# A change to a kernel

A Trainium2 kernel in raw Bass. Each change is traced through the code before it is run; then its result is given, and at the end why.

## The inputs

The reference program's inputs, by name, type and shape:

~~~text
L0_attn_x: float32 [2, 1024, 128]
L0_attn_in_proj_w: float32 [512, 128]
L0_attn_conv_w: float32 [256, 1, 4]
L0_attn_conv_b: float32 [256]
L0_attn_x_proj_w: float32 [96, 256]
L0_attn_dt_proj_w: float32 [256, 64]
L0_attn_dt_proj_b: float32 [256]
L0_attn_A_log: float32 [256, 16]
L0_attn_Dp: float32 [256]
L0_attn_out_proj_w: float32 [128, 256]
L0_ffn_weight: float32 [128, 128]
L0_ffn_bias: float32 [128]
L1_attn_A_log: float32 [16]
L1_attn_B: float32 [16, 128]
L1_attn_C: float32 [128, 16]
L1_attn_D: float32 [128]
L1_attn_W_delta: float32 [128, 128]
L1_attn_b_delta: float32 [128]
L1_ffn_Wr: float32 [128, 8]
L1_ffn_norm_w: float32 [8, 128]
L1_ffn_Wg: float32 [8, 128, 256]
L1_ffn_Wu: float32 [8, 128, 256]
L1_ffn_Wd: float32 [8, 256, 128]
L1_ffn_f_norm: float32 [128]
L1_ffn_fWg: float32 [128, 64]
L1_ffn_fWu: float32 [128, 64]
L1_ffn_fWd: float32 [64, 128]
~~~

## The kernel

This version passes the check below. Parts that the changes do not touch are left out, as marked.

~~~python
from contextlib import ExitStack
import concourse.bass as bass
from concourse import mybir
F32 = mybir.dt.float32
F32R = mybir.dt.float32r
F16 = mybir.dt.float16
BF16 = mybir.dt.bfloat16
F8 = mybir.dt.float8e4
U32 = mybir.dt.uint32
ALU = mybir.AluOpType
ACT = mybir.ActivationFunctionType
AX = mybir.AxisListType
P = 128
BATCH, LENGTH = 2, 1024
TOKENS = BATCH * LENGTH
CHUNK = 512
BLOCKS = CHUNK // P
CHUNKS = TOKENS // CHUNK
PER_BATCH = LENGTH // CHUNK
HALVES = 2
INNER = HALVES * P
STATE = 16
RANK = 64
TAPS = 4
EXPERTS = 8
HIDDEN = 256
SIDE = 64
CAPACITY = 512
LN_EPS = 1e-5
RMS_EPS = 1e-6
UNITS = HALVES * STATE
STEPS = CHUNKS * UNITS
RING = 3
DRIVES = 6
PRODUCTS = 7
NONE = frozenset()
FOURTH = frozenset(range(1, UNITS, 4))
THIRD = frozenset(range(2, UNITS, 3))
ODD = frozenset(range(1, UNITS, 2))
PAIRED = (NONE, NONE, NONE, NONE)
QUARTER = frozenset(range(3, UNITS, 4))
MULTIPLIED = (QUARTER, QUARTER, THIRD, ODD)
ROWS = 4
GROUP = 2
NETS = EXPERTS + 1
EXP_LN = "natural_log_exp_and_others"
GELU = "gelu_and_others"
SILU = "silu_and_others"
PARAMS = {
# ... lines 50 to 59 left out
PARAM_COLS = _n
FIRST_COLS = AT["out_proj"][0]
STEP = tuple(k / HALVES for k in range(UNITS))
PLACES = {
# ... lines 64 to 77 left out
    "tensor": {
# ... lines 79 to 93 left out
        "finish 3": (-11.3131, -10.6667, -10.1818, -9.5354, -7.9192, -7.596, -6.9495, -6.7879, -6.1414, -5.9798, -5.8182, -5.6566, -5.4949, -5.3333, -5.1717, -5.0101, -4.6869, -4.3636, -4.202, -4.0404, -3.7172, -3.3939, -3.2323, -2.9091, -2.5859, -2.4242, -2.101, -1.9394, -1.1313, -0.9697, -0.6465, -0.4848),
        "tail 2": (6.9495, 7.1111, 8.8889, 9.5354, 9.697, 11.1515, 11.4747, 12.1212, 12.4444, 12.9293, 13.2525, 13.7374, 14.2222, 14.3838, 16, 16.1616),
        "gate 2": (14.5455, 14.7071, 15.6768, 16.4848, 16.9697, 17.6162, 18.101, 19.0707, 19.2323, 19.7172, 20.3636, 20.6869, 21.6566, 21.8182, 22.6263, 22.7879, 23.7576),
        "up 2": (15.1919, 15.8384, 16.3232, 17.1313, 17.4545, 18.2626, 18.7475, 19.3939, 19.8788, 20.202, 21.1717, 21.3333, 22.1414, 22.303, 23.1111, 23.2727, 23.596),
        "tail 3": (0.6465, 0.8081, 1.9394, 2.4242, 2.5859, 3.5556, 4.0404, 4.8485, 5.4949, 6.4646, 6.9495, 8.0808, 8.404, 8.5657, 9.8586, 10.0202),
        "down 2": (17.2929, 17.7778, 18.9091, 20.5253, 21.0101, 21.9798, 23.4343, 23.9192, 24.2424),
        "gate 3": (8.7273, 8.8889, 9.0505, 9.2121, 10.6667, 10.8283, 10.9899, 11.1515, 12.1212, 12.4444, 12.6061, 13.5758, 13.7374, 13.899, 15.0303, 15.1919, 15.3535),
        "up 3": (9.3737, 9.5354, 9.697, 10.1818, 10.3434, 10.5051, 11.3131, 11.798, 11.9596, 12.2828, 13.0909, 13.2525, 14.0606, 14.3838, 14.5455, 14.7071, 15.5152),
        "down 3": (11.4747, 11.6364, 12.7677, 12.9293, 13.4141, 14.2222, 14.8687, 15.6768, 15.8384),
    },
    "scalar": {
        "pre 0": (0, 1.0127, 1.2152, 1.6203, 2.0253, 2.6329, 2.8354, 3.038, 3.2405),
        "split": (0.2025, 0.4051, 0.6076, 0.8101, 1.4177, 1.8228, 2.2278, 2.4304),
        "step 0": (3.443, 3.6456, 3.8481, 5.0633, 5.2658, 5.6709, 5.8734, 6.481, 6.6835, 7.0886, 7.2911, 7.4937, 7.6962, 7.8987, 8.1013, 8.3038, 8.5063, 8.7089, 8.9114, 9.1139, 9.3165, 9.9241, 10.1266, 10.3291, 10.5316, 10.7342, 10.9367, 11.1392, 11.3418, 11.5443, 11.7468, 11.9494),
        "pre 1": (-11.9494, -11.7468, -11.5443, -11.3418, -11.1392, -10.5316, -9.9241, -9.7215, -9.1139),
# ... lines 109 to 152 left out
    "vector": {
# ... lines 154 to 177 left out
        "fin 1": (31.2982, 31.8596),
        "gated 3": (0.1404, 5.7544),
        "join 2": (21.4737, 21.8947, 22.3158, 22.5965, 23.1579, 23.4386, 23.7193, 24.2807, 24.4211, 24.5614, 25.1228, 25.2632, 25.6842, 25.8246, 26.1053, 26.386, 26.9474),
        "tail 3": (6.1754, 6.4561, 6.7368, 6.8772, 7.5789, 7.8596, 8, 8.8421, 9.4035, 9.9649, 10.2456, 10.6667, 11.0877, 11.3684, 11.6491, 12.4912),
        "accum 2": (23.0175, 23.2982, 24.1404, 24.7018, 24.9825, 25.5439, 26.5263, 26.807, 27.2281),
        "fin 2": (27.5088, 27.7895),
        "join 3": (11.9298, 12.0702, 12.2105, 12.3509, 12.6316, 12.7719, 13.0526, 13.193, 13.4737, 13.614, 14.0351, 14.3158, 14.4561, 14.7368, 15.0175, 15.1579, 15.2982),
        "accum 3": (12.9123, 13.3333, 13.7544, 13.8947, 14.1754, 14.5965, 14.8772, 15.4386, 15.5789),
        "fin 3": (15.7193, 15.8596),
    },
}
class Marks:
    def __init__(self, sem, names):
        self.sem, self.names = sem, names.split()
        assert len(set(self.names)) == len(self.names)
    def done(self, c, name):
        return c * len(self.names) + self.names.index(name) + 1
def build(nc, x_t, params, w_gate, w_up, w_down, bc_dram, out):
    with ExitStack() as ctx:
        def sb(name, shape, dt=F32):
            return ctx.enter_context(nc.sbuf_tensor(name, shape, dt))
        def bank(name):
            return ctx.enter_context(nc.psum_tensor(name, [P, 512], F32))
        def sem(name):
            return ctx.enter_context(nc.semaphore(name))
        par = sb("par", [P, PARAM_COLS])
        def par_of(name):
            a, w = AT[name]
            return par[:, a:a + w]
# ... lines 207 to 215 left out
        w_in = {k: [sb(f"{k}{part}", [P, EXPERTS, HIDDEN], F32R) for part in range(2)] for k in ("wg", "wu")}
        wd = sb("wd", [P, EXPERTS, 2, P])
# ... lines 218 to 226 left out
        before = sb("before", [P, P], BF16)
# ... lines 228 to 232 left out
        hidden = sb("hidden", [P, 2, 2, CHUNK])
        sp_relu = sb("sp_relu", [P, HALVES, CHUNK])
        acc = sb("acc", [P, BLOCKS, P])
        result = acc
# ... lines 237 to 258 left out
        rstd = sb("rstd", [P, BLOCKS])
# ... lines 260 to 277 left out
        hn_parts = [sb(f"hn_part{part}", [P, CHUNK], F32R) for part in range(2)]
# ... lines 279 to 294 left out
        late = sb("late", [P, BLOCKS, EXPERTS])
        kept = sb("kept", [P, BLOCKS])
        weight0 = sb("weight0", [P, BLOCKS, EXPERTS])
        net_weight = sb("net_weight", [P, BLOCKS, NETS])
# ... lines 299 to 301 left out
        stats4 = sb("stats4", [P, BLOCKS, 6])
        moments4 = sb("moments4", [P, BLOCKS, 2])
        var_log4 = sb("var_log4", [P, BLOCKS])
        rstd4 = sb("rstd4", [P, BLOCKS])
        shift4 = sb("shift4", [P, BLOCKS])
        ps_y = bank("ps_y")
        ps_state = [bank(f"ps_state{i}") for i in range(RING)]
        ps_tail = bank("ps_tail")
        ps_net = [bank("ps_net0"), bank("ps_net1")]
        ps_acc = bank("ps_acc")
        LAST = CHUNKS - 1
        def pre_bank(c, k):
            return (*ps_net, ps_tail, ps_acc, *ps_state)[k] if c == 0 else ps_net[k % 2]
        def banks_of(c):
            return [*ps_net, *ps_state] if c == LAST else ps_net
        def net_place(e, kind, f):
            return 4 * e + 2 * (kind == "wu") + f if e < EXPERTS else 4 * e + (kind == "wu")
        def net_bank(c, e, kind, f):
            banks = banks_of(c)
            return banks[net_place(e, kind, f) % len(banks)]
        def out_bank(c, e):
            return ps_y if c == LAST and e % 2 else ps_acc
        loaded_first = sem("loaded_first")
        loaded_x = [sem(f"loaded_x{c}") for c in range(CHUNKS)]
        loaded_rest = sem("loaded_rest")
        loaded_gate = sem("loaded_gate")
        loaded_up = sem("loaded_up")
        loaded_down = sem("loaded_down")
        stored = sem("stored")
# ... lines 331 to 360 left out
        tail_dve = Marks(sem("tail_dve"), "st1 mo1 sh1 r2 st2 mo2 sh2 rest drive scan keep st3 mo3 sh3 vr msq inv "
                         "lo lg top cen tot tinv probs sort where wf p1 p2 picked late over kept w0 w wsum xw red psum pbef")
        tail_pool = Marks(sem("tail_pool"), "bias")
        l1_pool = Marks(sem("l1_pool"), "b sp")
        l1_dve = Marks(sem("l1_dve"), "b sp")
        gate_pe = sem("gate_pe")
        gelu_act = sem("gelu_act")
        up_pe = sem("up_pe")
        hidden_dve = sem("hidden_dve")
        down_pe = sem("down_pe")
        acc_dve = sem("acc_dve")
        fin_act = Marks(sem("fin_act"), "l rstd result")
        fin_dve = Marks(sem("fin_dve"), "st mo sh")
        def after(eng, marks, c, name):
            eng.wait_ge(marks.sem, marks.done(c, name))
        def delta_made(eng, c, h):
            if c == 0:
                after(eng, first_dve, 0, f"delta{h}")
            else:
                after(eng, delta_pool, c - 1, f"delta{h}")
        def l1_made(eng, c):
            if c == LAST:
                after(eng, l1_dve, 0, "sp")
            else:
                after(eng, l1_pool, c, "sp")
        def tokens(c):
            return c // PER_BATCH, c % PER_BATCH * CHUNK
        def block_of(ap, j):
            return ap[:, j * P:(j + 1) * P]
        def multiplied(g):
            return g % UNITS in MULTIPLIED[g // UNITS]
        def absorbed(g):
            return g % UNITS + 1 in PAIRED[g // UNITS]
        def count(which, g):
            return sum(map(which, range(g + 1)))
        def by_pool(g):
            return multiplied(g)
        def by_vector(g):
            return not multiplied(g)
        def summed(g):
            return not absorbed(g)
        def paired(g):
            return g % UNITS in PAIRED[g // UNITS]
        def made(eng, g):
            if multiplied(g):
                eng.wait_ge(product_pool, count(by_pool, g))
            else:
                eng.wait_ge(product_dve, count(by_vector, g))
        def added(eng, g):
            if absorbed(g):
                eng.wait_ge(pair_pool, count(paired, g + 1))
            else:
                eng.wait_ge(y_pe, count(summed, g))
        def carried(eng, g):
            which = by_pool if multiplied(g) else by_vector
            eng.wait_ge(carry_pool if multiplied(g) else carry_dve,
                        sum(which(i) for i in range(g + 1) if i // UNITS % PER_BATCH == 0))
        def blocks_of(ap):
            return ap.rearrange("p (j d) -> p j d", j=BLOCKS)
        def run(engine, **parts):
            places = PLACES[engine]
            order = sorted((STATE * c + at, c, i, k) for i, kind in enumerate(parts)
                           for c in range(1 if kind == "split" else CHUNKS)
                           for k, at in enumerate(places[f"{kind} {c}" if f"{kind} {c}" in places else kind]))
            for i in range(len(parts)):
                mine = [(c, k) for _, c, j, k in order if j == i]
                assert mine == sorted(mine)
            kinds = list(parts.values())
            for _, c, i, k in order:
                kinds[i](c, k)
        block = ctx.enter_context(nc.Block())
        @block.sync
        def _(sp):
            sp.dma_start(par[:, 0:FIRST_COLS], params[:, 0:FIRST_COLS]).then_inc(loaded_first, 16)
            for c in range(CHUNKS):
                b, t0 = tokens(c)
                sp.dma_start(x_in[:, b, TAPS - 1 + t0:TAPS - 1 + t0 + CHUNK],
                             x_t[:, c * CHUNK:(c + 1) * CHUNK]).then_inc(loaded_x[c], 16)
                if c == 0:
                    sp.dma_start(par[:, FIRST_COLS:], params[:, FIRST_COLS:]).then_inc(loaded_rest, 16)
            sp.dma_start(w_loaded["wg"], w_gate).then_inc(loaded_gate, 16)
            sp.dma_start(w_loaded["wu"], w_up).then_inc(loaded_up, 16)
            sp.dma_start(wd[:], w_down).then_inc(loaded_down, 16)
            def pair(m, ring, arrived, row, used):
                c, r = divmod(m, UNITS // 2)
                n = 2 * r % STATE
                if m >= ROWS:
                    for g in (2 * (m - ROWS), 2 * (m - ROWS) + 1):
                        used(sp, g)
                if r == 0:
                    sp.wait_ge(rows_out, 16 * (c + 1))
                sp.dma_start(ring[:, m % ROWS, :, :],
                             bc_dram[c % 2, None, row + n:row + n + 2, :].broadcast_to([P, 2, CHUNK])).then_inc(arrived[m % ROWS], 16)
            def driven(eng, g):
                eng.wait_ge(drive_pool, g + 1)
            def pre(c, k):
                if k == 4:
                    after(sp, pre_act, c, "low")
                    if c >= 2:
                        for i in range(ROWS):
                            sp.wait_ge(b_in[i], 16 * (UNITS // 2 // ROWS) * (c - 1))
                            sp.wait_ge(c_in[i], 16 * (UNITS // 2 // ROWS) * (c - 1))
                    sp.dma_start(bc_dram[c % 2], low[RANK:RANK + 2 * STATE, :]).then_inc(rows_out, 16)
            def step(c, k):
                g = c * UNITS + k
                if g == 0:
                    for m in range(ROWS - 1):
                        pair(m, b_row, b_in, 0, driven)
                        if m < ROWS - 2:
                            pair(m, c_row, c_in, STATE, made)
                if g % 2 == 0:
                    if g // 2 + ROWS - 2 < STEPS // 2:
                        pair(g // 2 + ROWS - 2, c_row, c_in, STATE, made)
                    if g // 2 + ROWS - 1 < STEPS // 2:
                        pair(g // 2 + ROWS - 1, b_row, b_in, 0, driven)
            def fin(c, k):
                after(sp, fin_act, c, "result")
                sp.dma_start(out[c * CHUNK:(c + 1) * CHUNK, :].rearrange("(j t) d -> t j d", j=BLOCKS),
                             result[:, :, :]).then_inc(stored, 16)
            run("sync", pre=pre, step=step, fin=fin)
            sp.wait_ge(stored, 16 * CHUNKS)
        @block.tensor
        def _(pe):
            mm, turn = nc.tensor.matmul, nc.tensor.transpose
            def setup():
                after(pe, setup_dve, 0, "diag")
                for h in range(HALVES):
                    for k in range(TAPS):
                        last = mm(block_of((ps_y, ps_acc)[h][:, :], k), in_x[:, h, :], conv_diag[:, h, k, :], start=True, stop=True)
                    last.then_inc(setup_pe.sem, 1)
            def pre(c, k):
# ... lines 492 to 496 left out
                if k < 2:
# ... lines 498 to 502 left out
                    if c > 2 and k == 0:
                        pe.wait_ge(gelu_act, 2 * NETS * (c - 2))
                        pe.wait_ge(hidden_dve, 2 * NETS * (c - 2))
                    pe.wait_ge(loaded_x[c], 16)
                    for tap in range(TAPS):
# ... lines 508 to 524 left out
            def finish(c, k):
                g = c * UNITS + k
                h, n = divmod(k, STATE)
                if n == 0:
# ... lines 529 to 531 left out
                    else:
                        pe.wait_ge(gated_dve, c * HALVES + h)
                    mm(ps_y[:, :], skip_diag[:, h, :], u[:, c % 2, h, :], start=True, stop=False).then_inc(skip_pe, 1)
                if absorbed(g):
                    return
                if paired(g):
                    pe.wait_ge(pair_pool, count(paired, g))
                else:
                    made(pe, g)
                mm(ps_y[:, :], ident, product[:, g % PRODUCTS, :], start=False, stop=(n == STATE - 1)).then_inc(y_pe, 1)
            def tail(c, k):
                q = c % 2
# ... lines 544 to 571 left out
                if k == 6:
                    after(pe, tail_act, c, "x2t")
                    mm(ps_tail[:, :], par_of("l1_delta"), x2_t[:, :], start=True, stop=True).then_inc(tail_pe.sem, 1)
                if k == 7:
                    after(pe, tail_act, c, "relu")
                    mm(ps_tail[0:STATE, :], par_of("l1_b"), x2_t[:, :], start=True, stop=True).then_inc(tail_pe.sem, 1)
                if k == 8:
                    after(pe, tail_act, c, "bx")
                    l1_made(pe, c)
                    mm(ps_tail[0:STATE, :], mean_w[:, :], l1_sp[:, :], start=True, stop=True).then_inc(tail_pe.sem, 1)
                if k == 9:
                    after(pe, tail_act, c, "decay")
# ... lines 584 to 608 left out
                        mm(o, before[:, :], picked[:, j, :], start=True, stop=False)
                        for i in range(j):
                            mm(o, ones[:, :], picked[:, i, :], start=False, stop=False)
                        last = mm(o, ones[:, :], picked_before[:, :], start=False, stop=True)
                    last.then_inc(tail_pe.sem, 1)
            def room(c, e, kind, f):
                place = net_place(e, kind, f) - len(banks_of(c))
                if place < 0:
                    return
                was, i = divmod(place, 4)
                m = NETS * c + was
                if i < 2:
                    pe.wait_ge(gelu_act, 2 * m + i + 1)
                else:
                    pe.wait_ge(hidden_dve, 2 * m + i - 1)
            def layer_in(c, kind, e, f):
                for i, (wp, hp) in enumerate(((0, 0), (0, 1), (1, 0))):
                    last = mm(net_bank(c, e, kind, f)[:, :], w_in[kind][wp][:, e, f * P:(f + 1) * P], hn_parts[hp][:, :],
                              start=(i == 0), stop=(i == 2))
                return last
            def gate(c, i):
                e, f = divmod(i, 2)
                if i == 0:
                    after(pe, tail_act, c, "hi")
                    after(pe, tail_dve, c, "lo")
                    if c + 2 < CHUNKS:
                        after(pe, pre_act, c + 2, "relu1")
                    if c == 0:
                        pe.wait_ge(split_dve, 2 * EXPERTS)
                        after(pe, setup_dve, 0, "side_u")
                        pe.wait_ge(loaded_down, 16)
                    if c:
                        pe.wait_ge(hidden_dve, 2 * NETS * c)
                        pe.wait_ge(gelu_act, 2 * NETS * c)
                room(c, e, "wg", f)
                if e == EXPERTS:
                    mm(net_bank(c, e, "wg", 0)[0:SIDE, :], side_g[:, :], hn_t[:, :], start=True, stop=True).then_inc(gate_pe, 2)
                else:
                    layer_in(c, "wg", e, f).then_inc(gate_pe, 1)
            def up(c, i):
                e, f = divmod(i, 2)
                if i == 0:
                    pe.wait_ge(gate_pe, 2 * NETS * c + 2)
                room(c, e, "wu", f)
                if e == EXPERTS:
                    mm(net_bank(c, e, "wu", 0)[0:SIDE, :], side_u[:, :], hn_t[:, :], start=True, stop=True).then_inc(up_pe, 2)
                else:
                    layer_in(c, "wu", e, f).then_inc(up_pe, 1)
            def down(c, e):
                m = NETS * c + e
                pe.wait_ge(hidden_dve, 2 * m + 2)
                if e == 0:
                    if c:
                        pe.wait_ge(acc_dve, NETS * c)
                elif c < LAST or e > 1:
                    pe.wait_ge(acc_dve, m - (c == LAST))
                for j in range(BLOCKS):
                    for f in range(2 if e < EXPERTS else 1):
                        if e < EXPERTS:
                            last = mm(block_of(out_bank(c, e)[:, :], j), hidden[:, m % 2, f, j * P:(j + 1) * P], wd[:, e, f, :],
                                      start=(f == 0), stop=(f == 1))
                        else:
                            last = mm(block_of(out_bank(c, e)[:, :], j), hidden[0:SIDE, m % 2, 0, j * P:(j + 1) * P],
                                      par_of("side_d")[0:SIDE, :], start=True, stop=True)
                last.then_inc(down_pe, 1)
            setup()
            run("tensor", pre=pre, finish=finish, tail=tail, gate=gate, up=up, down=down)
        @block.scalar
        def _(act):
            table = [None]
            def use(name):
                if table[0] != name:
                    nc.scalar.preload_act_table_set(name)
                    table[0] = name
            def do(marks, out_, in_, func, **kw):
                nc.scalar.activation(out_, in_, func, **kw).then_inc(marks.sem, 1)
            def copy(marks, out_, in_, **kw):
                nc.scalar.copy(out_, in_, **kw).then_inc(marks.sem, 1)
            def setup():
                use(EXP_LN)
                act.wait_ge(loaded_first, 16)
                act.wait_ge(pool_const, 3)
                do(setup_act, decay_rate[:, :, :], par_of("a_log").rearrange("p (h n) -> p h n", h=HALVES), ACT.Exp)
                act.wait_ge(loaded_rest, 16)
                do(setup_act, l1_rate[:, :], par_of("l1_a_log")[0:STATE, :], ACT.Exp)
                for h in range(HALVES):
                    after(act, setup_pe, 0, f"conv{h}")
                    copy(setup_act, conv_proj[:, h, :, :], (ps_y, ps_acc)[h][:, :].rearrange("p (k d) -> p k d", k=TAPS))
# ... lines 697 to 738 left out
            def split(c, e):
                for kind, loaded in (("wg", loaded_gate), ("wu", loaded_up)):
                    act.wait_ge(loaded, 16)
                    nc.scalar.mul(w_in[kind][0][:, e, :], w_loaded[kind][:, e, :],
                                  par_of("norm_w")[:, e:e + 1]).then_inc(split_act, 1)
            def step(c, k):
                g = c * UNITS + k
# ... lines 746 to 761 left out
            def rsqrt(marks, c, log, log_name, in_, eps_, out_):
                do(marks, log, in_, ACT.Ln, bias=eps_)
                after(act, marks, c, log_name)
                do(marks, out_, log, ACT.Exp, scale=-0.5)
            def normalise(marks, out_, of, scales, shifts):
                for j in range(BLOCKS):
                    last = nc.scalar.activation(out_[:, j, :], of(j), ACT.Identity,
                                                bias=shifts[:, j:j + 1], scale=scales[:, j:j + 1])
                last.then_inc(marks.sem, 1)
            def tail(c, k):
# ... lines 772 to 826 left out
                if k == 13:
                    after(act, tail_pe, c, "hnt")
                    if c:
                        act.wait_ge(gate_pe, 2 * NETS * c)
                        act.wait_ge(up_pe, 2 * NETS * c)
                    copy(tail_act, hn_t[:, :], ps_tail[:, :])
                    copy(tail_act, hn_parts[0][:, :], ps_tail[:, :])
# ... lines 834 to 837 left out
                if k == 16:
                    after(act, tail_dve, c, "xw")
                    if c:
                        act.wait_ge(stored, 16 * c)
                    for j in range(BLOCKS):
                        last = nc.scalar.mul(acc[:, j, :], x3[:, j, :], x_weight[:, j:j + 1])
                    last.then_inc(tail_act.sem, 1)
            def gate(c, i):
                e, f = divmod(i, 2)
                m = NETS * c + e
                rows, inc = (P, 1) if e < EXPERTS else (SIDE, 2)
                use(GELU)
                act.wait_ge(gate_pe, 2 * m + f + inc)
                if m >= GROUP:
                    act.wait_ge(hidden_dve, 2 * (m - GROUP) + 2)
                nc.scalar.activation(gelu[0:rows, m % GROUP, f, :], net_bank(c, e, "wg", f)[0:rows, :], ACT.Gelu).then_inc(gelu_act, inc)
            def fin(c, k):
                if k == 0:
                    use(EXP_LN)
                    after(act, fin_dve, c, "mo")
                    rsqrt(fin_act, c, var_log4[:, :], "l", moments4[:, :, 1], eps[:, 0:1], rstd4[:, :])
                if k == 1:
                    after(act, fin_dve, c, "sh")
                    normalise(fin_act, result, lambda j: acc[:, j, :], rstd4, shift4)
            setup()
            run("scalar", pre=pre, split=split, step=step, tail=tail, gate=gate, fin=fin)
        @block.gpsimd
        def _(pool):
# ... lines 866 to 868 left out
            def settle(c, h):
                q = c % 2
                if c == 0:
                    return
                after(pool, rest_dve, c, f"rest{h}")
                after(pool, pre_act, c, f"relu{h}")
                nc.gpsimd.tensor_tensor(delta[:, q, h, :], sp_relu[:, h, :], delta[:, q, h, :],
                                        ALU.subtract).then_inc(delta_pool.sem, 1)
                after(pool, delta_pool, c - 1, f"b{h}")
                after(pool, pre_act, c, f"ln{h}")
                nc.gpsimd.tensor_tensor(delta[:, q, h, :], delta[:, q, h, :], sp_ln[:, h, :],
                                        ALU.add).then_inc(delta_pool.sem, 1)
            def make_du(c, h):
                delta_made(pool, c, h)
                if c:
                    pool.wait_ge(drive_pool, UNITS * (c - 1) + STATE * (h + 1))
                nc.gpsimd.tensor_tensor(du[:, h, :], delta[:, c % 2, h, :], u[:, c % 2, h, :], ALU.mult).then_inc(du_pool, 1)
# ... lines 886 to 901 left out
            def tail(c, k):
                if k == 2:
                    after(pool, tail_act, c, "x1")
                    nc.gpsimd.tensor_tensor(x1_bias[:, :, :], x1[:, :, :],
                                            par_of("ffn_b")[:, None, :].broadcast_to([P, BLOCKS, P]),
                                            ALU.add).then_inc(tail_pool.sem, 1)
                if k == 7 and c < LAST:
                    after(pool, tail_dve, c, "rest")
                    after(pool, tail_act, c, "relu")
                    nc.gpsimd.tensor_tensor(l1_sp[:, :], l1_relu, l1_sp[:, :], ALU.subtract).then_inc(l1_pool.sem, 1)
                    after(pool, l1_pool, c, "b")
                    after(pool, tail_act, c, "ln")
                    nc.gpsimd.tensor_tensor(l1_sp[:, :], l1_sp[:, :], l1_ln, ALU.add).then_inc(l1_pool.sem, 1)
            def multiply(c, k):
                g = c * UNITS + k
# ... lines 917 to 928 left out
            def pair(c, k):
                g = c * UNITS + k
                if not paired(g):
                    return
                made(pool, g - 1)
                made(pool, g)
                nc.gpsimd.tensor_tensor(product[:, g % PRODUCTS, :], product[:, (g - 1) % PRODUCTS, :],
                                        product[:, g % PRODUCTS, :], ALU.add).then_inc(pair_pool, 1)
            run("gpsimd", settle=settle, du=make_du, step=step, multiply=multiply, pair=pair, tail=tail)
        @block.vector
        def _(dve):
            v = nc.vector
            def do(marks, ins):
                ins.then_inc(marks.sem, 1)
            def own(marks, c, name):
                dve.wait_ge(marks.sem, marks.done(c, name))
            def setup():
                dve.wait_ge(loaded_first, 16)
                for h in range(HALVES):
                    for k in range(TAPS):
                        i = h * TAPS + k
                        last = v.tensor_scalar(conv_diag[:, h, k, :], ident, conv_w[:, i:i + 1], None, ALU.mult)
                do(setup_dve, last)
                do(setup_dve, v.memset(x_in[:, :, 0:TAPS - 1], 0.0))
                for h in range(HALVES):
                    last = v.tensor_scalar(skip_diag[:, h, :], ident, skip[:, h:h + 1], None, ALU.mult)
                do(setup_dve, last)
                dve.wait_ge(loaded_rest, 16)
                after(dve, setup_act, 0, "l1_exp")
                v.tensor_scalar(l1_rate[:, :], l1_rate[:, :], -1.0, None, ALU.mult)
                do(setup_dve, v.tensor_scalar(decay_rate[:, :, :], decay_rate[:, :, :], -1.0, None, ALU.mult))
                do(setup_dve, v.memset(ones[:, :], 1.0))
                w = par_of("ffn_w")
                do(setup_dve, v.tensor_scalar(ffn_t[:, :], w, 128.0, -128.0, ALU.min, ALU.max))
                own(setup_dve, 0, "clip")
                do(setup_dve, v.tensor_copy(ffn_small[:, :], ffn_t[:, :], saturate=False))
                do(setup_dve, v.tensor_scalar(ffn_t2[:, :], w, 448.0, -448.0, ALU.min, ALU.max))
                own(setup_dve, 0, "clip_half")
                do(setup_dve, v.tensor_scalar(ffn_half[:, :], ffn_t2[:, :], 0.5, None, ALU.mult, saturate=False))
                own(setup_dve, 0, "half_a")
                do(setup_dve, v.tensor_scalar(ffn_big[:, :], ffn_half[:, :], 2.0, None, ALU.mult))
                do(setup_dve, v.tensor_copy(ffn_t[:, :], ffn_small[:, :]))
                do(setup_dve, v.tensor_tensor(ffn_t3[:, :], ffn_t2[:, :], ffn_t2[:, :], ALU.mult))
                own(setup_dve, 0, "mask")
                do(setup_dve, v.tensor_tensor(ffn_big[:, :], ffn_big[:, :], ffn_t[:, :], ALU.subtract))
                own(setup_dve, 0, "diff")
                do(setup_dve, v.scalar_tensor_tensor(ffn_t3[:, :], ffn_t3[:, :], 4096.0, ffn_big[:, :], ALU.is_ge, ALU.mult))
                own(setup_dve, 0, "mix")
                do(setup_dve, v.tensor_tensor(ffn_q[:, :], ffn_t3[:, :], ffn_t[:, :], ALU.add))
                do(setup_dve, v.tensor_copy(before[:, :], par_of("before")))
                do(setup_dve, v.scalar_tensor_tensor(l1_diag[:, :], ident, par_of("l1_d"), ident, ALU.mult, ALU.add))
                do(setup_dve, v.tensor_scalar(side_g[:, :], par_of("side_g"), par_of("f_norm"), None, ALU.mult))
                do(setup_dve, v.tensor_scalar(side_u[:, :], par_of("side_u"), par_of("f_norm"), None, ALU.mult))
                v.memset(picked_before[:, :], 0.0)
                v.memset(picked_sum[:, :], 0.0)
            def split(c, e):
                norm = par_of("norm_w")[:, e:e + 1]
                for i, (kind, loaded) in enumerate((("wg", loaded_gate), ("wu", loaded_up))):
                    high, low_part = (x[:, e, :] for x in w_in[kind])
                    dve.wait_ge(loaded, 16)
                    dve.wait_ge(split_act, 2 * e + i + 1)
                    v.scalar_tensor_tensor(low_part, w_loaded[kind][:, e, :], norm, high, ALU.mult,
                                           ALU.subtract).then_inc(split_dve, 1)
            def make_delta(c, h):
                q = c % 2
                after(dve, pre_act, c, f"one{h}")
                do(rest_dve, v.scalar_tensor_tensor(delta[:, q, h, :], delta[:, q, h, :], 1.0, sp_exp[:, :],
                                                    ALU.subtract, ALU.subtract))
                if c:
                    return
                own(rest_dve, c, f"rest{h}")
                do(first_dve, v.tensor_tensor(delta[:, q, h, :], sp_relu[:, h, :], delta[:, q, h, :], ALU.subtract))
                own(first_dve, c, f"b{h}")
                after(dve, pre_act, c, f"ln{h}")
                do(first_dve, v.tensor_tensor(delta[:, q, h, :], delta[:, q, h, :], sp_ln[:, h, :], ALU.add))
            def step(c, k):
                g = c * UNITS + k
                h, n = divmod(k, STATE)
                first = c % PER_BATCH == 0
                dve.wait_ge(drive_pool, g + 1)
                if not first:
                    carried(dve, g - UNITS)
                dve.wait_ge(decay_act, g + 1)
                state = ps_state[g % RING]
                v.tensor_tensor_scan(drive[:, g % DRIVES, :] if multiplied(g) else state[:, :], state[:, :], drive[:, g % DRIVES, :],
                                     0.0 if first else carry[:, h, n:n + 1], ALU.mult, ALU.add).then_inc(state_dve, 1)
# ... lines 1015 to 1029 left out
            def gated(c, h):
                added(dve, UNITS * c + STATE * (h + 1) - 1)
                v.tensor_tensor(res_gate[:, c % 2, h, :], res_gate[:, c % 2, h, :], ps_y[:, :], ALU.mult).then_inc(gated_dve, 1)
            def layer_norm_stats(marks, c, of, st, mo):
                for j in range(BLOCKS):
                    last = v.bn_stats(stats[:, j, :], of(j))
                do(marks, last)
                own(marks, c, st)
                for j in range(BLOCKS):
                    last = v.bn_aggr(moments[:, j, :], stats[:, j, :])
                do(marks, last)
            def layer_norm_shift(marks, act_marks, c, r, means, scales, shifts):
                after(dve, act_marks, c, r)
                do(marks, v.scalar_tensor_tensor(shifts[:, :], means, -1.0, scales[:, :], ALU.mult, ALU.mult))
            def each(ap):
                return ap[:, :, None].broadcast_to([P, BLOCKS, EXPERTS])
            def tail(c, k):
# ... lines 1047 to 1095 left out
                if k == 12:
                    after(dve, tail_act, c, "hi")
                    if c:
                        dve.wait_ge(gate_pe, 2 * NETS * c)
                        dve.wait_ge(up_pe, 2 * NETS * c)
                    do(tail_dve, v.tensor_tensor(hn_parts[1][:, :], ps_tail[:, :], hn_parts[0][:, :], ALU.subtract))
                if k == 13:
# ... lines 1103 to 1133 left out
                if k == 15:
# ... lines 1135 to 1140 left out
                    if c:
                        dve.wait_ge(acc_dve, NETS * c)
                    do(tail_dve, v.tensor_reduce(overflow, late[:, :, :], AX.X, ALU.max))
                    own(tail_dve, c, "over")
# ... lines 1145 to 1152 left out
                    do(tail_dve, v.tensor_reduce(picked_new[:, :], picked[:, :, :].rearrange("p j e -> p e j"), AX.X, ALU.add))
                    own(tail_dve, c, "red")
                    do(tail_dve, v.tensor_tensor(picked_sum[:, :], picked_sum[:, :], picked_new[:, :], ALU.add))
                    own(tail_dve, c, "psum")
                    do(tail_dve, v.tensor_copy(picked_before[:, :], picked_sum[:, :]))
            def join(c, i):
                e, f = divmod(i, 2)
                m = NETS * c + e
                rows, inc = (P, 1) if e < EXPERTS else (SIDE, 2)
                if m >= 2:
                    dve.wait_ge(down_pe, m - 1)
                dve.wait_ge(gelu_act, 2 * m + f + inc)
                dve.wait_ge(up_pe, 2 * m + f + inc)
                v.tensor_tensor(hidden[0:rows, m % 2, f, :], gelu[0:rows, m % GROUP, f, :],
                                net_bank(c, e, "wu", f)[0:rows, :],
                                ALU.mult).then_inc(hidden_dve, inc)
            def accum(c, e):
                m = NETS * c + e
                dve.wait_ge(down_pe, m + 1)
                if e:
                    dve.wait_ge(acc_dve, m)
                else:
                    after(dve, tail_act, c, "acc")
                for j in range(BLOCKS):
                    last = v.scalar_tensor_tensor(acc[:, j, :], block_of(out_bank(c, e)[:, :], j), net_weight[:, j, e:e + 1],
                                                  acc[:, j, :], ALU.mult, ALU.add)
                last.then_inc(acc_dve, 1)
            def fin(c, k):
                if k == 0:
                    dve.wait_ge(acc_dve, NETS * (c + 1))
                    for j in range(BLOCKS):
                        last = v.bn_stats(stats4[:, j, :], acc[:, j, :])
                    do(fin_dve, last)
                    own(fin_dve, c, "st")
                    for j in range(BLOCKS):
                        last = v.bn_aggr(moments4[:, j, :], stats4[:, j, :])
                    do(fin_dve, last)
                if k == 1:
                    layer_norm_shift(fin_dve, fin_act, c, "rstd", moments4[:, :, 0], rstd4, shift4)
            setup()
            run("vector", delta=make_delta, split=split, step=step, finish=finish, gated=gated, tail=tail, join=join, accum=accum, fin=fin)
def kernel(**inputs):
# ... lines 1195 to 1198 left out
    def halves(w):
        return w.reshape(HALVES, P, -1).transpose(1, 0, 2).reshape(P, -1)
    def padded(w):
        return np.concatenate([w, np.zeros((P - w.shape[0], w.shape[1]), w.dtype)])
# ... lines 1203 to 1241 left out
    ins = [nc.dram_tensor(k, w.shape, F32, kind="ExternalInput").ap() for k, w in arrays.items()]
    ins.append(nc.dram_tensor("bc_dram", (2, 2 * STATE, CHUNK), F32, kind="Internal").ap())
    out = nc.dram_tensor("out", (TOKENS, P), F32, kind="ExternalOutput").ap()
# ... lines 1245 to 1248 left out
~~~

## The check

Each version is built for the chip and then run in the instruction-level simulator with its race detector on. The run must end, and the outputs must be finite and agree with the reference within bounds. A version can fail by a data race, a semaphore race, a deadlock, NaN or inf, wrong values, a read of memory that it has not written, or a refusal by the build. The simulator fills memory that was never written with NaN and refuses most reads of bytes that still belong to an earlier tile. The race detector takes semaphore waits and drains, with what follows from them, as order. Queue order serves between TensorE's matmuls and transposes, except in the row-tile case below; on another engine it does not order a compute instruction's write after an earlier compute instruction's read, whatever the distance. It also counts as data races, when nothing orders them, two engines on one PSUM bank and 32-partition quadrant, reads included; two matmuls from different row tiles of one tiling mode into one bank and quadrant; and two Pool instructions in which different Q7 cores both read or both write the same 16 partitions, the cores being counted from each operand's start partition. A wait on an engine's compute instruction covers its earlier compute instructions. Most reads of SBUF or PSUM bytes last written under another tensor's name are refused, padding included.

## Change 1, to the kernel above

~~~diff
--- before.py
+++ after.py
@@ -97,9 +97,9 @@
         "up 2": (15.1919, 15.8384, 16.3232, 17.1313, 17.4545, 18.2626, 18.7475, 19.3939, 19.8788, 20.202, 21.1717, 21.3333, 22.1414, 22.303, 23.1111, 23.2727, 23.596),
         "tail 3": (0.6465, 0.8081, 1.9394, 2.4242, 2.5859, 3.5556, 4.0404, 4.8485, 5.4949, 6.4646, 6.9495, 8.0808, 8.404, 8.5657, 9.8586, 10.0202),
         "down 2": (17.2929, 17.7778, 18.9091, 20.5253, 21.0101, 21.9798, 23.4343, 23.9192, 24.2424),
-        "gate 3": (8.7273, 8.8889, 9.0505, 9.2121, 10.6667, 10.8283, 10.9899, 11.1515, 12.1212, 12.4444, 12.6061, 13.5758, 13.7374, 13.899, 15.0303, 15.1919, 15.3535),
-        "up 3": (9.3737, 9.5354, 9.697, 10.1818, 10.3434, 10.5051, 11.3131, 11.798, 11.9596, 12.2828, 13.0909, 13.2525, 14.0606, 14.3838, 14.5455, 14.7071, 15.5152),
-        "down 3": (11.4747, 11.6364, 12.7677, 12.9293, 13.4141, 14.2222, 14.8687, 15.6768, 15.8384),
+        "gate 3": (8.7273, 9.0505, 9.2121, 10.1818, 10.3434, 10.9899, 11.1515, 11.798, 11.9596, 12.6061, 12.7677, 13.4141, 13.5758, 14.2222, 14.3838, 15.0303, 15.1919,),
+        "up 3": (8.8889, 9.3737, 9.5354, 10.5051, 10.6667, 11.3131, 11.4747, 12.1212, 12.2828, 12.9293, 13.0909, 13.7374, 13.899, 14.5455, 14.7071, 15.3535, 15.5152,),
+        "down 3": (9.697, 10.8283, 11.6364, 12.4444, 13.2525, 14.0606, 14.8687, 15.6768, 15.8384,),
     },
     "scalar": {
         "pre 0": (0, 1.0127, 1.2152, 1.6203, 2.0253, 2.6329, 2.8354, 3.038, 3.2405),
@@ -181,8 +181,8 @@
         "tail 3": (6.1754, 6.4561, 6.7368, 6.8772, 7.5789, 7.8596, 8, 8.8421, 9.4035, 9.9649, 10.2456, 10.6667, 11.0877, 11.3684, 11.6491, 12.4912),
         "accum 2": (23.0175, 23.2982, 24.1404, 24.7018, 24.9825, 25.5439, 26.5263, 26.807, 27.2281),
         "fin 2": (27.5088, 27.7895),
-        "join 3": (11.9298, 12.0702, 12.2105, 12.3509, 12.6316, 12.7719, 13.0526, 13.193, 13.4737, 13.614, 14.0351, 14.3158, 14.4561, 14.7368, 15.0175, 15.1579, 15.2982),
-        "accum 3": (12.9123, 13.3333, 13.7544, 13.8947, 14.1754, 14.5965, 14.8772, 15.4386, 15.5789),
+        "join 3": (11.9298, 12.0702, 12.2105, 12.3509, 12.6316, 12.9123, 13.0526, 13.3333, 13.4737, 13.7544, 13.8947, 14.1754, 14.3158, 14.5965, 14.7368, 15.0175, 15.1579,),
+        "accum 3": (12.7719, 13.193, 13.614, 14.0351, 14.4561, 14.8772, 15.2982, 15.4386, 15.5789,),
         "fin 3": (15.7193, 15.8596),
     },
 }
@@ -314,11 +314,21 @@
             return (*ps_net, ps_tail, ps_acc, *ps_state)[k] if c == 0 else ps_net[k % 2]
         def banks_of(c):
             return [*ps_net, *ps_state] if c == LAST else ps_net
-        def net_place(e, kind, f):
-            return 4 * e + 2 * (kind == "wu") + f if e < EXPERTS else 4 * e + (kind == "wu")
-        def net_bank(c, e, kind, f):
+        def turn_of(c, i):
+            return (0, 0) if c == LAST and i == 0 else divmod(i + (c == LAST), 2)
+        def is_side(c, p):
+            return p == (0 if c == LAST else EXPERTS)
+        def net_of(c, p):
+            return p if c < LAST else EXPERTS if p == 0 else p - 1
+        def net_place(c, p, kind, f):
+            if is_side(c, p):
+                return 4 * p + (kind == "wu")
+            return 4 * p - 2 * (c == LAST) + 2 * (kind == "wu") + f
+        def net_bank(c, p, kind, f):
             banks = banks_of(c)
-            return banks[net_place(e, kind, f) % len(banks)]
+            return banks[net_place(c, p, kind, f) % len(banks)]
+        def last_bank(j):
+            return (ps_tail, ps_acc, ps_state[RING - 1], ps_y)[j]
         def out_bank(c, e):
             return ps_y if c == LAST and e % 2 else ps_acc
         loaded_first = sem("loaded_first")
@@ -368,9 +378,11 @@
         up_pe = sem("up_pe")
         hidden_dve = sem("hidden_dve")
         down_pe = sem("down_pe")
+        last_pe = sem("last_pe")
         acc_dve = sem("acc_dve")
         fin_act = Marks(sem("fin_act"), "l rstd result")
         fin_dve = Marks(sem("fin_dve"), "st mo sh")
+        end_dve = Marks(sem("end_dve"), "acc0 st0 acc1 mo0 st1 acc2 mo1 st2 acc3 mo2 st3 mo3 half1 half2")
         def after(eng, marks, c, name):
             eng.wait_ge(marks.sem, marks.done(c, name))
         def delta_made(eng, c, h):
@@ -474,11 +486,18 @@
                     if g // 2 + ROWS - 1 < STEPS // 2:
                         pair(g // 2 + ROWS - 1, b_row, b_in, 0, driven)
             def fin(c, k):
+                if c == LAST:
+                    for half in range(2):
+                        after(sp, end_dve, 0, f"half{half + 1}")
+                        t0 = c * CHUNK + half * 2 * P
+                        sp.dma_start(out[t0:t0 + 2 * P, :].rearrange("(j t) d -> t j d", j=2),
+                                     result[:, 2 * half:2 * half + 2, :]).then_inc(stored, 16)
+                    return
                 after(sp, fin_act, c, "result")
                 sp.dma_start(out[c * CHUNK:(c + 1) * CHUNK, :].rearrange("(j t) d -> t j d", j=BLOCKS),
                              result[:, :, :]).then_inc(stored, 16)
             run("sync", pre=pre, step=step, fin=fin)
-            sp.wait_ge(stored, 16 * CHUNKS)
+            sp.wait_ge(stored, 16 * (CHUNKS + 1))
         @block.tensor
         def _(pe):
             mm, turn = nc.tensor.matmul, nc.tensor.transpose
@@ -612,10 +631,13 @@
                         last = mm(o, ones[:, :], picked_before[:, :], start=False, stop=True)
                     last.then_inc(tail_pe.sem, 1)
             def room(c, e, kind, f):
-                place = net_place(e, kind, f) - len(banks_of(c))
+                place = net_place(c, e, kind, f) - len(banks_of(c))
                 if place < 0:
                     return
-                was, i = divmod(place, 4)
+                if c == LAST and place < 2:
+                    pe.wait_ge(hidden_dve if place else gelu_act, 2 * NETS * c + 2)
+                    return
+                was, i = divmod(place + 2 * (c == LAST), 4)
                 m = NETS * c + was
                 if i < 2:
                     pe.wait_ge(gelu_act, 2 * m + i + 1)
@@ -623,11 +645,11 @@
                     pe.wait_ge(hidden_dve, 2 * m + i - 1)
             def layer_in(c, kind, e, f):
                 for i, (wp, hp) in enumerate(((0, 0), (0, 1), (1, 0))):
-                    last = mm(net_bank(c, e, kind, f)[:, :], w_in[kind][wp][:, e, f * P:(f + 1) * P], hn_parts[hp][:, :],
+                    last = mm(net_bank(c, e, kind, f)[:, :], w_in[kind][wp][:, net_of(c, e), f * P:(f + 1) * P], hn_parts[hp][:, :],
                               start=(i == 0), stop=(i == 2))
                 return last
             def gate(c, i):
-                e, f = divmod(i, 2)
+                e, f = turn_of(c, i)
                 if i == 0:
                     after(pe, tail_act, c, "hi")
                     after(pe, tail_dve, c, "lo")
@@ -641,16 +663,16 @@
                         pe.wait_ge(hidden_dve, 2 * NETS * c)
                         pe.wait_ge(gelu_act, 2 * NETS * c)
                 room(c, e, "wg", f)
-                if e == EXPERTS:
+                if is_side(c, e):
                     mm(net_bank(c, e, "wg", 0)[0:SIDE, :], side_g[:, :], hn_t[:, :], start=True, stop=True).then_inc(gate_pe, 2)
                 else:
                     layer_in(c, "wg", e, f).then_inc(gate_pe, 1)
             def up(c, i):
-                e, f = divmod(i, 2)
+                e, f = turn_of(c, i)
                 if i == 0:
                     pe.wait_ge(gate_pe, 2 * NETS * c + 2)
                 room(c, e, "wu", f)
-                if e == EXPERTS:
+                if is_side(c, e):
                     mm(net_bank(c, e, "wu", 0)[0:SIDE, :], side_u[:, :], hn_t[:, :], start=True, stop=True).then_inc(up_pe, 2)
                 else:
                     layer_in(c, "wu", e, f).then_inc(up_pe, 1)
@@ -662,14 +684,24 @@
                         pe.wait_ge(acc_dve, NETS * c)
                 elif c < LAST or e > 1:
                     pe.wait_ge(acc_dve, m - (c == LAST))
+                ends = c == LAST and e == EXPERTS
+                if ends:
+                    after(pe, tail_dve, c, "late")
                 for j in range(BLOCKS):
-                    for f in range(2 if e < EXPERTS else 1):
-                        if e < EXPERTS:
-                            last = mm(block_of(out_bank(c, e)[:, :], j), hidden[:, m % 2, f, j * P:(j + 1) * P], wd[:, e, f, :],
-                                      start=(f == 0), stop=(f == 1))
-                        else:
-                            last = mm(block_of(out_bank(c, e)[:, :], j), hidden[0:SIDE, m % 2, 0, j * P:(j + 1) * P],
-                                      par_of("side_d")[0:SIDE, :], start=True, stop=True)
+                    bank_ = last_bank(j) if ends else out_bank(c, e)
+                    if ends and j == BLOCKS - 1:
+                        pe.wait_ge(acc_dve, m)
+                    if is_side(c, e):
+                        last = mm(block_of(bank_[:, :], j), hidden[0:SIDE, m % 2, 0, j * P:(j + 1) * P],
+                                  par_of("side_d")[0:SIDE, :], start=True, stop=True)
+                    else:
+                        for f in range(2):
+                            last = mm(block_of(bank_[:, :], j), hidden[:, m % 2, f, j * P:(j + 1) * P],
+                                      wd[:, net_of(c, e), f, :], start=(f == 0), stop=(f == 1))
+                    if ends:
+                        last.then_inc(last_pe, 1)
+                if ends:
+                    return
                 last.then_inc(down_pe, 1)
             setup()
             run("tensor", pre=pre, finish=finish, tail=tail, gate=gate, up=up, down=down)
@@ -843,9 +875,9 @@
                         last = nc.scalar.mul(acc[:, j, :], x3[:, j, :], x_weight[:, j:j + 1])
                     last.then_inc(tail_act.sem, 1)
             def gate(c, i):
-                e, f = divmod(i, 2)
+                e, f = turn_of(c, i)
                 m = NETS * c + e
-                rows, inc = (P, 1) if e < EXPERTS else (SIDE, 2)
+                rows, inc = (SIDE, 2) if is_side(c, e) else (P, 1)
                 use(GELU)
                 act.wait_ge(gate_pe, 2 * m + f + inc)
                 if m >= GROUP:
@@ -854,9 +886,12 @@
             def fin(c, k):
                 if k == 0:
                     use(EXP_LN)
-                    after(act, fin_dve, c, "mo")
+                    if c == LAST:
+                        after(act, end_dve, 0, "mo3")
+                    else:
+                        after(act, fin_dve, c, "mo")
                     rsqrt(fin_act, c, var_log4[:, :], "l", moments4[:, :, 1], eps[:, 0:1], rstd4[:, :])
-                if k == 1:
+                if k == 1 and c < LAST:
                     after(act, fin_dve, c, "sh")
                     normalise(fin_act, result, lambda j: acc[:, j, :], rstd4, shift4)
             setup()
@@ -1156,9 +1191,9 @@
                     own(tail_dve, c, "psum")
                     do(tail_dve, v.tensor_copy(picked_before[:, :], picked_sum[:, :]))
             def join(c, i):
-                e, f = divmod(i, 2)
+                e, f = turn_of(c, i)
                 m = NETS * c + e
-                rows, inc = (P, 1) if e < EXPERTS else (SIDE, 2)
+                rows, inc = (SIDE, 2) if is_side(c, e) else (P, 1)
                 if m >= 2:
                     dve.wait_ge(down_pe, m - 1)
                 dve.wait_ge(gelu_act, 2 * m + f + inc)
@@ -1168,16 +1203,52 @@
                                 ALU.mult).then_inc(hidden_dve, inc)
             def accum(c, e):
                 m = NETS * c + e
+                if c == LAST and e == EXPERTS:
+                    accum_last(m)
+                    return
+                net = net_of(c, e)
                 dve.wait_ge(down_pe, m + 1)
                 if e:
                     dve.wait_ge(acc_dve, m)
                 else:
                     after(dve, tail_act, c, "acc")
                 for j in range(BLOCKS):
-                    last = v.scalar_tensor_tensor(acc[:, j, :], block_of(out_bank(c, e)[:, :], j), net_weight[:, j, e:e + 1],
+                    last = v.scalar_tensor_tensor(acc[:, j, :], block_of(out_bank(c, e)[:, :], j), net_weight[:, j, net:net + 1],
                                                   acc[:, j, :], ALU.mult, ALU.add)
                 last.then_inc(acc_dve, 1)
+            def accum_last(m):
+                net = EXPERTS - 1
+                def add(j):
+                    dve.wait_ge(last_pe, j + 1)
+                    if j == 0:
+                        dve.wait_ge(acc_dve, m)
+                    do(end_dve, v.scalar_tensor_tensor(acc[:, j, :], block_of(last_bank(j)[:, :], j), net_weight[:, j, net:net + 1],
+                                                       acc[:, j, :], ALU.mult, ALU.add))
+                def count(j):
+                    own(end_dve, 0, f"acc{j}")
+                    do(end_dve, v.bn_stats(stats4[:, j, :], acc[:, j, :]))
+                def mean(j):
+                    own(end_dve, 0, f"st{j}")
+                    do(end_dve, v.bn_aggr(moments4[:, j, :], stats4[:, j, :]))
+                add(0)
+                count(0)
+                for j in range(1, BLOCKS):
+                    add(j)
+                    mean(j - 1)
+                    count(j)
+                mean(BLOCKS - 1)
             def fin(c, k):
+                if c == LAST:
+                    if k == 0:
+                        return
+                    after(dve, fin_act, c, "rstd")
+                    own(end_dve, 0, "mo3")
+                    for j in range(BLOCKS):
+                        last = v.tensor_scalar(result[:, j, :], acc[:, j, :], moments4[:, j, 0:1], rstd4[:, j:j + 1],
+                                               ALU.subtract, ALU.mult)
+                        if j % 2:
+                            do(end_dve, last)
+                    return
                 if k == 0:
                     dve.wait_ge(acc_dve, NETS * (c + 1))
                     for j in range(BLOCKS):
~~~

### Trace

**Step 1. Inventory.**
- PLACES tensor: new queue positions for "gate 3", "up 3", "down 3"; "tail 3" stays.
- PLACES vector: "join 3" and "accum 3" move; the scalar table is not in the diff.
- Helpers: `turn_of`, `is_side`, `net_of`, `net_place`, `net_bank`. In the last chunk the side net goes first. `last_bank` names ps_tail, ps_acc, ps_state[2], ps_y.
- Semaphores: `last_pe` and `end_dve` (14 marks).
- Sync `fin`: two half stores; final wait 16*5.
- Tensor: `room`, `layer_in`, `gate`, `up`, `down`; the last down spreads over four banks.
- Scalar: `gate` indices; the last `fin` waits for `mo3` and skips normalise.
- Vector: `join`, `accum`, `accum_last`, and `fin` using tensor_scalar.

**Step 2. Do indices and counts agree in chunk 3?** `turn_of` gives i=0 → (0,0), i=1 → (1,0), i=2 → (1,1), i=16 → (8,1): 17 turns. m at p=0 is 27. The side gate adds 2, so gate_pe reaches 56; `2*m + f + inc` = 56, and `up` waits for 54+2 = 56. For p=1, f=0 the wait is 57. At p=8, `net_of` gives 7, and `accum_last` uses EXPERTS-1 = 7. Side uses column 8 of `net_weight`. Values agree.

**Step 3. Does `room` name the right occupant?** There are five banks. Side takes places 0 and 1; p=1 takes 2..5; p=8 takes 30..33. Place 5 evicts 0: gelu_act 56. Place 6 evicts 1: hidden_dve 56. Place 7 evicts 2: divmod(4,4) = (1,0), gelu_act 2*28+1 = 57, the gelu of p=1, f=0. Place 33 evicts 28 (p=7 up f=0): divmod(30,4) = (7,2), hidden_dve 69. Each matches. Earlier chunks keep the old formula.

**Step 4. Are the four last banks free?** Down 8 waits for hidden_dve 72, all joins. It waits for acc_dve 34, so accum 6 has left ps_acc. ps_state[2] last held place 29, read by a join before 72. ps_y waits for `acc_dve` m = 35, accum 7. ps_tail is guarded by `late`; the operands of that mark are left out. Each block has its own start/stop pair, so no open group shares a bank. Reads of block j touch bank j while the PE goes to another bank, so no printed collision appears.

**Step 5. End marks.** Emission is acc0 st0 acc1 mo0 st1 acc2 mo1 st2 acc3 mo2 st3 mo3 half1 half2, the declared order. `own(... "st0")` orders moments4 after earlier VectorE reads; `acc0` does that for stats4. ACT's rstd is fin_act 9+2 = 11, produced by rsqrt. ACT's earlier read of rstd4 in normalise is ordered through stored 48, tail_act "acc", accum 0, then `mo3`. The in-place write of acc follows `own mo3`. tensor_scalar with two [P,1] fp32 scalars has matching dtypes. Stores: 3+2 = 5 increments of 16, total 80. The two halves share `stored`, but only the full 80 is waited for. All close.

**Step 6. Queue order on the PE in chunk 3.** Sorted: tail k=13 at 8.5657, g0 8.7273, u0 8.8889, g1, g2 9.2121, u1 9.3737, u2 9.5354, d0 9.697, tail k=14 9.8586, tail k=15 10.0202, g3 10.1818. Before the change d0 stood at 11.4747, behind both tail parts. So d0 now blocks PE tail parts 14 and 15 until `pe.wait_ge(hidden_dve, 2 * m + 2)` = 56, which only join 0 supplies.

**Step 7. Where is join 0 on VectorE?** Tail 3: k=12 at 11.0877 (`lo`), k=13 at 11.3684, k=14 at 11.6491, then join 0 at 11.9298, and k=15 at 12.4912. Join 0 therefore stands behind VectorE's parts 13 and 14. After `lo` the declared marks are `lg top cen tot ... picked`, the router work. Does that work need PE part 14? PE part 14 reads `picked`, the counts. The logits need the transposed hn, whose mark `hnt` precedes `hi` and `lo`; part 14 is the natural place for them. If VectorE's `lg` waits for PE part 14, the cycle is d0 → join 0 → VectorE part 13 → PE part 14 → d0. The waits of PE part 14 and VectorE part 13 are in left-out lines, so this edge is likely and not proved.

**Step 8. Does anything before d0 already need VectorE's join in the old order?** The old seven operations before part 14 used places 0,1,4,5,2,3,6. Their `room` waits were only gelu_act. The new d0 is the first PE wait on hidden_dve of this chunk ahead of part 14. That is a real change of dependency.

**Step 9. Second ordering question, on ACT.** d2 at 11.6364 now stands before g7 (11.798) and waits for acc_dve m-1 = 28, accum 0, which waits for tail_act "acc". Formerly d2 was at 12.7677, behind g0..g10. ACT's part 16 must now precede ACT's gate 7. ACT's positions for chunk 3 are left out and unaltered, so this remains a second possible cycle.

**Step 10. Remaining order.** join 3 (p=2, m=29) waits for down_pe 28, which d0 gives. join 5 waits for d1. join 7 waits for d2, behind accum 0 at 12.7719, which is earlier than 13.3333. join 9 needs d3, so accum 1 at 13.193. join 15 needs d6, so accum 4 at 14.4561. The pattern holds to d8, whose accum 7 at 15.4386 precedes accum 8.

**Step 11. Weighing.** Data, banks, counts and marks close on the printed lines. What stays open is queue order: d0 moved ahead of PE tail parts 14 and 15 while join 0 stays behind VectorE's router parts, with the ACT order as a lesser risk. The forecast is a deadlock in the last chunk, held with moderate confidence because the deciding waits are not printed.

Verdict before the run: it deadlocks (chance of passing: 38 in 100).

### Result

The version passed the check.

## Why change 1 passed

A near version deadlocked:

~~~text
DeadlockException: Deadlock detected!
simulate(): machine quiescent with 11 timeline(s) still parked — deadlock:
  Core 0: PE waits for DVE, DVE waits for PE.
  Core 0: PE is stuck at I-1798 (Matmult, kernel.py:648): hidden_dve (Sem151) is 54 and must be >= 56. DVE I-5517 (TensorTensor, kernel.py:1201) would add 2, but comes 1 instruction after I-5516, where DVE is stuck; 16 more instructions would add to it.
  Core 0: DVE is stuck at I-5516 (EventSemaphore, just before kernel.py:1201): up_pe (Sem150) is 54 and must be >= 56. PE I-1802 (Matmult, kernel.py:676) would add 2, but comes 4 instructions after I-1798, where PE is stuck; 16 more instructions would add to it.
[cut]
~~~

From that version to this one:

~~~diff
--- before.py
+++ after.py
@@ -98,7 +98,7 @@
         "tail 3": (0.6465, 0.8081, 1.9394, 2.4242, 2.5859, 3.5556, 4.0404, 4.8485, 5.4949, 6.4646, 6.9495, 8.0808, 8.404, 8.5657, 9.8586, 10.0202),
         "down 2": (17.2929, 17.7778, 18.9091, 20.5253, 21.0101, 21.9798, 23.4343, 23.9192, 24.2424),
-        "gate 3": (8.7273, 8.8889, 9.0505, 9.2121, 10.6667, 10.8283, 10.9899, 11.1515, 12.1212, 12.4444, 12.6061, 13.5758, 13.7374, 13.899, 15.0303, 15.1919, 15.3535),
-        "up 3": (9.3737, 9.5354, 9.697, 10.1818, 10.3434, 10.5051, 11.3131, 11.798, 11.9596, 12.2828, 13.0909, 13.2525, 14.0606, 14.3838, 14.5455, 14.7071, 15.5152),
-        "down 3": (11.4747, 11.6364, 12.7677, 12.9293, 13.4141, 14.2222, 14.8687, 15.6768, 15.8384),
+        "gate 3": (8.7273, 9.0505, 9.2121, 10.1818, 10.3434, 10.9899, 11.1515, 11.798, 11.9596, 12.6061, 12.7677, 13.4141, 13.5758, 14.2222, 14.3838, 15.0303, 15.1919,),
+        "up 3": (8.8889, 9.3737, 9.5354, 10.5051, 10.6667, 11.3131, 11.4747, 12.1212, 12.2828, 12.9293, 13.0909, 13.7374, 13.899, 14.5455, 14.7071, 15.3535, 15.5152,),
+        "down 3": (9.697, 10.8283, 11.6364, 12.4444, 13.2525, 14.0606, 14.8687, 15.6768, 15.8384,),
     },
     "scalar": {
@@ -182,6 +182,6 @@
         "accum 2": (23.0175, 23.2982, 24.1404, 24.7018, 24.9825, 25.5439, 26.5263, 26.807, 27.2281),
         "fin 2": (27.5088, 27.7895),
-        "join 3": (11.9298, 12.0702, 12.2105, 12.3509, 12.6316, 12.7719, 13.0526, 13.193, 13.4737, 13.614, 14.0351, 14.3158, 14.4561, 14.7368, 15.0175, 15.1579, 15.2982),
-        "accum 3": (12.9123, 13.3333, 13.7544, 13.8947, 14.1754, 14.5965, 14.8772, 15.4386, 15.5789),
+        "join 3": (11.9298, 12.0702, 12.2105, 12.3509, 12.6316, 12.9123, 13.0526, 13.3333, 13.4737, 13.7544, 13.8947, 14.1754, 14.3158, 14.5965, 14.7368, 15.0175, 15.1579,),
+        "accum 3": (12.7719, 13.193, 13.614, 14.0351, 14.4561, 14.8772, 15.2982, 15.4386, 15.5789,),
         "fin 3": (15.7193, 15.8596),
     },
~~~

The tightest place is `room` for gate 3, the first half of p=2. Its place is 6, five banks are in use, so it reuses the bank of place 1, the side net's up output. The branch `pe.wait_ge(hidden_dve if place else gelu_act, 2 * NETS * c + 2)` waits for hidden_dve 56. Only join 0 supplies that, and join 0 itself waits for up_pe 56, which up 0 supplies. So up 0 must stand before gate 3 on TensorE.

It now does: gate 0 is at 8.7273, up 0 at 8.8889, gate 3 at 10.1818. Down 0, at 9.697, also waits for 56 and also follows up 0.

The near version kept the old places, gate 3 at 9.2121 and up 0 at 9.3737. Its message shows PE at the first matmul of a `layer_in` with hidden_dve 54, needing 56. DVE is parked on up_pe 54, and the side up matmul is 4 instructions behind: three matmuls of gate 3, then its own wait. The old table was safe with the old numbering: gate 3 had place 5, reused place 0, and waited only for a gelu.

The deciding rule comes from the code and the message: an engine parked on a wait does not issue its later increment.

On a chip. No chip run of this version is shown, and a pass in the simulator leaves that open.

The trace in hindsight. Step 7 went wrong, and step 11 rested on it. "the natural place for them" put the logits in PE part 14 with no printed wait behind it, and a guessed edge became the forecast. The near run refutes it: DVE was parked just before join 0, past its parts 13 and 14, while PE was stuck at gate 3, ahead of its own part 14. VectorE therefore reaches join 0 without PE part 14, and down 0 closes no cycle there.

Step 3 computed "Place 6 evicts 1: hidden_dve 56" correctly but closed on the value alone. It never asked whether up 0, which join 0 needs, stands ahead of that wait. Step 6 printed the order g0, u0, g1, g2, u1, u2, d0, g3, which answers this at once. Step 8 is right about the old places. The second cycle suspected in step 9 does not occur in the passing version.

To carry over. When the order of nets or the bank numbering changes under a fixed issue table, take each bank-reuse wait, find the instruction that ends its chain on the same engine, and check that it is issued earlier. A dependency supposed in unprinted lines should stay an open question, not become the forecast.
